# A change to a kernel

A Trainium2 kernel in raw Bass. Each change is traced through the code before it is run; then its result is given, and at the end why.

## The inputs

From the reference program:

~~~python
kernel_name = 'mk_xattn_ffn_d1_seqx_r8_2634f3'
~~~

The reference program's inputs, by name, type and shape:

~~~text
x: float32 [32, 56, 256]
ctx_2048: float32 [32, 1500, 256]
mask_BxS2_bf1: bool [32, 1500]
L0_xattn_Wq: float32 [256, 256]
L0_xattn_Wk: float32 [256, 64]
L0_xattn_Wv: float32 [256, 64]
L0_xattn_Wo: float32 [256, 256]
L0_ffn_gate_w: float32 [256, 32]
L0_ffn_wg: float32 [32, 256, 96]
L0_ffn_wu: float32 [32, 256, 96]
L0_ffn_wd: float32 [32, 96, 256]
L0_ffn_sg: float32 [256, 192]
L0_ffn_su: float32 [256, 192]
L0_ffn_sd: float32 [192, 256]
~~~

## The kernel

This version passes the check below. Parts that the changes do not touch are left out, as marked.

~~~python
from contextlib import ExitStack
import numpy as np
import concourse.bass as bass
from concourse import mybir
F32 = mybir.dt.float32
BF16 = mybir.dt.bfloat16
U8 = mybir.dt.uint8
F32R = mybir.dt.float32r
ALU = mybir.AluOpType
ACT = mybir.ActivationFunctionType
AX_X = mybir.AxisListType.X
B, NQ, D = 32, 56, 256
NK = 1500
G, J, DH = 4, 4, 16
H = G * J
T = B * NQ
NT = T // 128
BLK = 448
NBLK = T // BLK
E, TOPK, FE, FS = 32, 6, 96, 192
HID = E * FE + FS
NH = -(-HID // 128)
HP = NH * 128
EPS = 1e-5
THIRD = [(0, 512), (512, 512), (1024, NK - 1024)]
CHUNK = [(c, min(128, NK - c)) for c in range(0, NK, 128)]
NC = len(CHUNK)
QH = H * NQ
TQ = 2 * NQ
NU = 3 * 2 * G
# ... lines 31 to 51 left out
    last = sum(cost[w[0]] for w in work) - UNITS_END
    order, done, n = [], 0, 0
# ... lines 54 to 63 left out
UNITS_BEGIN, UNITS_END, UNITS_BURST = 80, 330, 2
KV_STEPS = (2, 6, 10)
ORDER = batch_order()
QBANDS = [0, 0, 0, 1, 1, 2]
NBAND = len(QBANDS)
BANDS = NBAND * DH
EXTRA = BANDS
MASKROW = EXTRA + 12
ROWS = MASKROW + 1
MASKED = -2.0 ** 100
VSTEPS = [1, 2, 4]
UP = list(range(16, 32)) * 2
CREDIT = 2
def _dram_in(nc, name, shape, dt):
    return nc.dram_tensor(name, shape, dt, kind="ExternalInput").ap()
def build(nc, x_nat, x_tr, ctx_tr, mask, w_q, w_kv, w_o, gate_w, w_moe, c_ident, c_identb, c_krows,
          c_qrows, c_sel, out_tr):
    ctx = ExitStack()
    with ctx:
        def sb(name, shape, dt, scope=ctx):
            return scope.enter_context(nc.sbuf_tensor(name, shape, dt))
        def sem(name):
            return ctx.enter_context(nc.semaphore(name))
        ident = sb("ident", [128, 128], F32)
        identb = sb("identb", [128, 128], BF16)
        wq = sb("wq", [128, 2, D], F32)
        wkv = sb("wkv", [128, 2, 128], F32)
        wo = sb("wo", [128, J, D], F32)
        gate = sb("gate", [128, 2, E], F32)
        resid = sb("resid", [128, 2, T], F32)
        attn = sb("attn", [128, J, T], F32)
        stats = sb("stats", [128, NT, 6], F32)
        mv = sb("mv", [128, NT, 2], F32)
        var = sb("var", [128, NT], F32)
        std = sb("std", [128, NT], F32)
        rstd = sb("rstd", [128, NT], F32)
        newt = sb("newt", [128, NT], F32)
        warm = sb("warm", [1, 2], F32)
        att = ExitStack()
        qst = sb("qst", [ROWS, H, T], BF16, att)
# ... lines 104 to 123 left out
        xnat = attn_flat[:, 0:NT * D].rearrange("p (n d) -> p n d", d=D)
        xnT = attn_flat[:, NT * D:NT * D + 2 * T].rearrange("p (h t) -> p h t", h=2)
# ... lines 126 to 128 left out
        att.close()
        wmoe = sb("wmoe", [128, NH, 6, 128], F32)
        assert NH * 6 * 128 * 4 <= H * T * 2 + 2 * 2 * NK * 4
        x1nat, x2T = xnat, xnT
        score = sb("score", [128, NT, E + 2], F32)
        top8 = sb("top8", [128, NT, 8], F32)
        rest = sb("rest", [128, NT, E + 2], F32)
        chosen = sb("chosen", [128, NT, E], F32)
        wsum = sb("wsum", [128, NT], F32)
        wrec = sb("wrec", [128, NT], F32)
        cres = sb("cres", [128, NT, E], F32)
        cparts = sb("cparts", [128, NT, 3 * E], BF16)
        combine = sb("combine", [3 * E + 1, T], BF16)
        sel = sb("sel", [3 * E + 1, HP], BF16)
        silu = [sb(f"silu{p}", [128, BLK], F32) for p in range(2)]
        gated = sb("gated", [128, BLK], F32)
        hid = sb("hid", [128, BLK], F32)
        x2p = [sb(f"x2p{a}", [128, 2, T], F32R) for a in range(2)]
        hidp = [[sb(f"hidp{p}{a}", [128, BLK], F32R) for a in range(2)] for p in range(2)]
        wgup = [[sb(f"wgup{p}{a}", [128, 4, 128], F32R) for a in range(2)] for p in range(2)]
        wdp = [[sb(f"wdp{p}{a}", [128, 2, 128], F32R) for a in range(2)] for p in range(2)]
        stp = [ctx.enter_context(nc.psum_tensor(f"stp{p}", [128, 2, 512], F32)) for p in range(2)]
        sbk = [ctx.enter_context(nc.psum_tensor(f"sbk{p}", [128, 512], F32)) for p in range(2)]
        obk = ctx.enter_context(nc.psum_tensor("obk", [128, 512], F32))
        misc = ctx.enter_context(nc.psum_tensor("misc", [128, 512], F32))
        sbkb = sbk[0][:, :].bitcast(BF16)
        qbank = [stp[0][:, 0, :], stp[0][:, 1, :], stp[1][:, 0, :], stp[1][:, 1, :]]
        k_parts = nc.dram_tensor("k_parts", (2, 3, DH * G, NK), BF16, kind="Internal").ap()
        q_parts = nc.dram_tensor("q_parts", (2, 128, 3, T), BF16, kind="Internal").ap()
        mask_bias = nc.dram_tensor("mask_bias", (B, NK), BF16, kind="Internal").ap()
# ... lines 159 to 168 left out
        vec = sem("vec")
        var_done = sem("var_done")
        std_done = sem("std_done")
        xn_done = sem("xn_done")
        xt_ready = sem("xt_ready")
        xt_done = sem("xt_done")
# ... lines 175 to 198 left out
        norm_step = sem("norm_step")
        y_ready = sem("y_ready")
        res_done = sem("res_done")
        x1t_ready = sem("x1t_ready")
        x1_done = sem("x1_done")
        lg_ready = sem("lg_ready")
        score_done = sem("score_done")
        cp_done = sem("cp_done")
        ct_ready = sem("ct_ready")
        ct_done = sem("ct_done")
        sel_in = sem("sel_in")
        NWP = 4
        WP = [(n * NH // NWP, (n + 1) * NH // NWP) for n in range(NWP)]
        w_in = [sem(f"w_in{n}") for n in range(NWP)]
        gu_ready = sem("gu_ready")
        x2_high = sem("x2_high")
        x2_cut = sem("x2_cut")
        gu_cut = [sem("gu_high"), sem("gu_low")]
        d_cut = [sem("d_high"), sem("d_low")]
        silu_done = sem("silu_done")
# ... lines 219 to 223 left out
        def first_batch(part):
            part(-2, -1, 0, kv=True)
        def over_batches(eng, part):
            part(-1, -1, 1, kv=True, turn=True)
            part(-1, -1, 1, nxt=True)
            part(0, 0, 0, now=True, nxt=True, turn=True, kv=True)
            part(1, 0, 1, now=True, nxt=True, turn=True, kv=True, end=True)
            with eng.Fori(1, B // 2 - 1) as i:
                for p in range(2):
                    part(2 * i + p, i, p, now=True, nxt=True, turn=True, kv=True, end=True)
            part(B - 2, B // 2 - 1, 0, now=True, nxt=True, turn=True, end=True)
            part(B - 1, B // 2 - 1, 1, now=True, end=True)
            part(B, B // 2, 0, end=True)
        def included(now, nxt, turn, kv, end):
            has = {"st": now, "pv": now, "u": nxt, "qb": nxt, "mx": nxt, "kv": kv, "last": end, "o": end}
            return [w for w in ORDER if (turn if w == ("vt", 2) else kv if w[0] == "vt" else has[w[0]])]
        def wait_weights(eng, k):
            for n, (a, _) in enumerate(WP):
                if k == a:
                    eng.wait_ge(w_in[n], 16)
        @block.sync
        def _(sync):
            def load_kvin(p):
                sync.dma_start(kvin[p][:, :, :], ctx_tr[p].rearrange("(h p) k -> p h k", p=128)) \
                    .then_inc(kvin_in[p], 16)
            sync.dma_start(maskin, mask).then_inc(mask_in, 16)
            sync.dma_start(xnat, x_nat.rearrange("(n p) d -> p n d", p=128)).then_inc(x_in, 16)
            sync.dma_start(ident[:, :], c_ident).then_inc(wkv_in, 16)
            sync.dma_start(wkv[:, :, :], w_kv.rearrange("(h p) n -> p h n", p=128)).then_inc(wkv_in, 16)
            load_kvin(0)
# ... lines 254 to 286 left out
            def row(a, r):
                return a[bass.ds(r, 1), :]
            def load_ctx(r, n):
                sync.wait_ge(kv_ready, 3 * (r - 1))
                src = ctx_tr[bass.ds(r, 1)].rearrange("o (h p) k -> p (o h) k", p=128)
                sync.dma_start(kvin[n][:, :, :], src).then_inc(kvin_in[n], 16)
# ... lines 293 to 317 left out
        def _(pe):
            def turn(src, n, banks, ready, before, base):
                pe.wait_ge(before, base + 2 * n + 2)
                if n >= 2:
                    pe.wait_ge(xt_done, base // 2 + n - 1)
                for a in range(2):
                    for h in range(2):
                        mm = pe.transpose(banks[n % 2][:, h * 256 + a * 128:h * 256 + a * 128 + 128],
                                          src[:, 2 * n + a, h * 128:h * 128 + 128], ident[:, :])
                mm.then_inc(ready, 1)
            def scores(b, p, c):
                k0, ks = CHUNK[c]
                if c == 0:
                    pe.wait_ge(qmax_done, b + 1)
                pe.wait_ge(exp_done, NC * b + c - 1 + CREDIT)
                for g in range(G):
                    mm = pe.matmul(stp[c % 2][0:ks, g // 2, (g % 2) * 224:(g % 2) * 224 + 224],
                                   kst[p][:, g, k0:k0 + ks], qb[p][:, g * 224:g * 224 + 224], start=True, stop=True)
                mm.then_inc(st_ready, 1)
# ... lines 337 to 359 left out
            def project(b, i, p, t, h):
                k0, ks = THIRD[t]
                if h == 0:
                    if not isinstance(b, int) or b or t:
                        pe.wait_ge(v_done, 4 * b + (VSTEPS[t - 1] if t else 0))
                    if t == 0:
                        pe.wait_ge(kvin_in[p], 16 * (i + 1))
                mm = pe.matmul(misc[:, 0:ks], wkv[:, h, :], kvin[p][:, h, k0:k0 + ks], start=(h == 0), stop=(h == 1))
                if h == 1:
                    mm.then_inc(kv_ready, 1)
            def turn_v(b, p, t):
                pe.wait_ge(kv_out, 2 * (3 * b + t) + 2)
                for a in range(4):
                    ks = CHUNK[4 * t + a][1]
                    mm = pe.transpose(misc[0:ks, a * 128:a * 128 + 128],
                                      kvf[(p + t) % 2][:, a * 128:a * 128 + ks], ident[:, :])
                mm.then_inc(vt_ready, 1)
            def turn_max(b):
                pe.wait_ge(nmax_step, 5 * (b + 1))
                for q in range(2 * G):
                    mm = pe.transpose(sbkb[EXTRA:EXTRA + 3, q * TQ:q * TQ + TQ], nparts[:, q, :],
                                      identb[0:TQ, 0:TQ])
                mm.then_inc(nmaxT_ready, 1)
# ... lines 383 to 402 left out
            for n in range(NT // 2):
                turn(xnat, n, sbk, xt_ready, xn_done, 0)
            pe.wait_ge(xt_done, NT // 2)
            pe.wait_ge(wq_in, 16)
            for m in range(2):
                for t in range(NBLK):
                    if m:
                        pe.wait_ge(q_out, 2 * (NBLK * (m - 1) + t + 1))
                    for h in range(2):
                        mm = pe.matmul(qbank[t][:, 0:BLK], wq[:, h, m * 128:m * 128 + 128],
                                       xnT[:, h, bass.ds(t * BLK, BLK)], start=(h == 0), stop=(h == 1))
                    mm.then_inc(q_ready, 1)
            pe.wait_ge(q_out, 4 * NBLK)
            pe.wait_ge(small_in, 48)
            pe.wait_ge(rows_in, 48)
            over_batches(pe, part)
            for t in range(NBLK):
                pe.wait_ge(norm_step, 4 * B)
                if t >= 2:
                    pe.wait_ge(res_done, t - 1)
                for h in range(2):
                    for j in range(J):
                        mm = pe.matmul(stp[t % 2][:, h, 0:BLK], wo[:, j, h * 128:h * 128 + 128],
                                       attn[:, j, bass.ds(t * BLK, BLK)], start=(j == 0), stop=(j == J - 1))
                mm.then_inc(y_ready, 1)
            pe.wait_ge(res_done, NBLK)
            for n in range(NT // 2):
                if n >= 2:
                    pe.wait_ge(x1_done, n - 1)
                for a in range(2):
                    for h in range(2):
                        c0 = (2 * n + a) * 128
                        mm = pe.transpose(sbk[n % 2][:, a * 256 + h * 128:a * 256 + h * 128 + 128],
                                          resid[:, h, c0:c0 + 128], ident[:, :])
                mm.then_inc(x1t_ready, 1)
            pe.wait_ge(x1_done, NT // 2)
            for n in range(NT // 2):
                turn(x1nat, n, sbk, xt_ready, xn_done, NT)
            pe.wait_ge(xt_done, NT)
            for n in range(NT):
                for h in range(2):
                    mm = pe.matmul(misc[:, n * E:n * E + E], x2T[:, h, n * 128:n * 128 + 128], gate[:, h, :],
                                   start=(h == 0), stop=(h == 1))
            mm.then_inc(lg_ready, 1)
            pe.wait_ge(cp_done, 1)
            pe.wait_ge(score_done, 1)
            combT = [obk[:, :].bitcast(BF16), misc[:, :].bitcast(BF16)]
            for n in range(NT):
                mm = pe.transpose(combT[n // 8][0:3 * E, n % 8 * 128:n % 8 * 128 + 128], cparts[:, n, :], identb[:, :])
            mm.then_inc(ct_ready, 1)
            pe.wait_ge(ct_done, 2)
            pe.wait_ge(sel_in, 16)
            pe.wait_ge(x2_cut, NT // 2)
            PARTS = [(0, 0), (0, 1), (1, 0)]
            def down(s, k):
                pe.wait_ge(hid_step, 4 * s + 4)
                pe.wait_ge(d_cut[1], s + 1)
                for h in range(2):
                    for n, (a, z) in enumerate(PARTS):
                        mm = pe.matmul([obk, misc][h][:, 0:BLK], wdp[k % 2][a][:, h, :], hidp[k % 2][z][:, :],
                                       start=(k == 0 and n == 0), stop=(k == NH - 1 and n == 2))
                mm.then_inc(down_done, 1)
            def tiles(t, first):
                for k in range(NH):
                    s = NH * t + k
# ... lines 468 to 488 left out
        def _(act):
            act.wait_ge(ones_set, 1)
            for n in range(CREDIT):
                nc.scalar.activation(warm[:, n:n + 1], warm[:, n:n + 1], ACT.Exp).then_inc(exp_done, 1)
            act.wait_ge(var_done, 1)
            nc.scalar.activation(std[:, :], var[:, :], ACT.Sqrt).then_inc(std_done, 1)
            def take_v(b, p, t):
                act.wait_ge(vt_ready, 3 * b + t + 1)
                for a, z, ks in ([(0, 4, 128)] if t < 2 else [(0, 3, 128), (3, 4, CHUNK[-1][1])]):
                    nc.scalar.copy(vaug[p][0:ks, 4 * t + a:4 * t + z, :, 0:DH],
                                          misc[0:ks, :].rearrange("k (c w g d) -> k c w g d", w=2, g=G, d=DH)
                                          [:, a:z, 1]).then_inc(v_done, 1)
            def part(b, i, p, now=False, nxt=False, turn=False, kv=False, end=False):
                for w in included(now, nxt, turn, kv, end):
                    if w[0] == "st":
                        c = w[1]
                        ks = CHUNK[c][1]
                        act.wait_ge(st_ready, NC * b + c + 1)
                        nc.scalar.activation(probs[c % 2][0:ks, :].rearrange("k (a n) -> k a n", a=2),
                                             stp[c % 2][0:ks, :, 0:448], ACT.Exp).then_inc(exp_done, 1)
                    elif w[0] == "vt" and w[1] == 2:
                        take_v(b + 1, (p + 1) % 2, 2)
                    elif w[0] == "vt":
                        take_v(b + 2, p, w[1])
                    elif w[0] == "kv" and w[2] == 1:
# ... lines 514 to 523 left out
                        nc.scalar.copy(kvf[n][:, 0:ts], misc[:, 0:ts]).then_inc(kv_out, 1)
            act.wait_ge(ones_set, 4)
            first_batch(part)
            for n in range(NT // 2):
                act.wait_ge(xt_ready, n + 1)
                nc.scalar.copy(xnT[:, :, n * 256:n * 256 + 256],
                               sbk[n % 2][:, :].rearrange("p (h t) -> p h t", h=2)).then_inc(xt_done, 1)
            for k in range(2 * NBLK):
                m, t = divmod(k, NBLK)
                act.wait_ge(q_ready, k + 1)
                nc.scalar.mul(qparts[m][:, 0, t * BLK:t * BLK + BLK], qbank[t][:, 0:BLK], DH ** -0.5) \
                    .then_inc(q_out, 1)
                if k >= 2:
                    act.wait_ge(q_cut, 3 * (k - 1))
                nc.scalar.mul(qf[k % 2][:, :], qbank[t][:, 0:BLK], DH ** -0.5).then_inc(q_out, 1)
            over_batches(act, part)
            for n in range(NT // 2):
                act.wait_ge(x1t_ready, n + 1)
                nc.scalar.copy(x1nat[:, 2 * n:2 * n + 2, :],
                               sbk[n % 2][:, :].rearrange("p (a d) -> p a d", a=2)).then_inc(x1_done, 1)
            act.wait_ge(var_done, 2)
            nc.scalar.activation(std[:, :], var[:, :], ACT.Sqrt).then_inc(std_done, 1)
            for n in range(NT // 2):
                act.wait_ge(xt_ready, NT // 2 + n + 1)
                nc.scalar.copy(x2p[0][:, :, n * 256:n * 256 + 256],
                               sbk[n % 2][:, :].rearrange("p (h t) -> p h t", h=2)).then_inc(x2_high, 1)
                nc.scalar.copy(x2T[:, :, n * 256:n * 256 + 256],
                               sbk[n % 2][:, :].rearrange("p (h t) -> p h t", h=2)).then_inc(xt_done, 1)
            act.wait_ge(lg_ready, 1)
            nc.scalar.activation(score[:, :, 0:E], misc[:, 0:NT * E].rearrange("p (n e) -> p n e", e=E),
                                 ACT.Sigmoid).then_inc(score_done, 1)
            def cut_gu(k):
                nc.scalar.copy(wgup[k % 2][0][:, :, :], wmoe[:, k, 0:4, :]).then_inc(gu_cut[0], 1)
            def cut_d(k):
                nc.scalar.copy(wdp[k % 2][0][:, :, :], wmoe[:, k, 4:6, :]).then_inc(d_cut[0], 1)
            def tiles(t, first):
                for k in range(NH):
                    act.wait_ge(gu_ready, NH * t + k + 1)
                    nc.scalar.activation(silu[k % 2][:, :], stp[k % 2][:, 0, 0:BLK], ACT.Silu).then_inc(silu_done, 1)
                    if first:
                        wait_weights(act, k + 2)
                    cut_gu((k + 2) % NH)
                    if not (first and k == 0):
                        cut_d((k - 1) % NH)
            wait_weights(act, 0)
            cut_gu(0)
            cut_gu(1)
# ... lines 571 to 576 left out
        def _(pool):
# ... lines 578 to 581 left out
            def take_q(b, p):
                nc.gpsimd.tensor_tensor(qs[p][:, :].rearrange("r (h q) -> r h q", h=H), qst[:, :, bass.ds(b * NQ, NQ)],
                                        zero[:, :].unsqueeze(2).to_broadcast([ROWS, H, NQ]), ALU.add) \
                    .then_inc(qs_done, 1)
            def part(b, i, p, now=False, nxt=False, turn=False, kv=False, end=False):
                for t in range(3 if kv else 0):
# ... lines 588 to 595 left out
                    nc.gpsimd.tensor_tensor(kparts[n][:, 1, 0:ts], kvf[n][0:64, 0:ts], kparts[n][:, 0, 0:ts],
                                            ALU.subtract).then_inc(k_cut, 1)
                    pool.wait_ge(k_cut, 3 * k + 2)
                    nc.gpsimd.tensor_tensor(kparts[n][:, 2, 0:ts], kres[:, 0:ts], kparts[n][:, 1, 0:ts],
                                            ALU.subtract).then_inc(k_cut, 1)
                    if now and t == 1:
                        pool.wait_ge(st_ready, NC * b + 1)
                        pool.wait_ge(qb_done, b + 1)
                        take_q(b + 2, p)
                if nxt and not now:
                    pool.wait_ge(ones_set, 4)
                    pool.wait_ge(rows_in, 48)
                    pool.wait_ge(qst_in, 16 * 2 * NBAND)
                    take_q(0, 0)
                    take_q(1, 1)
            first_batch(part)
            over_batches(pool, part)
            for n in range(NT // 2):
                pool.wait_ge(xt_done, NT // 2 + n + 1)
                c = slice(n * 256, n * 256 + 256)
                nc.gpsimd.tensor_tensor(x2p[1][:, :, c], x2T[:, :, c], x2p[0][:, :, c], ALU.subtract) \
                    .then_inc(x2_cut, 1)
            def cut_gu(s, k):
                pool.wait_ge(gu_cut[0], s + 1)
                nc.gpsimd.tensor_tensor(wgup[k % 2][1][:, :, :], wmoe[:, k, 0:4, :], wgup[k % 2][0][:, :, :],
                                        ALU.subtract).then_inc(gu_cut[1], 1)
            def cut_d(s, k):
                pool.wait_ge(d_cut[0], s + 1)
                nc.gpsimd.tensor_tensor(wdp[k % 2][1][:, :, :], wmoe[:, k, 4:6, :], wdp[k % 2][0][:, :, :],
                                        ALU.subtract).then_inc(d_cut[1], 1)
            def tiles(t, first):
                for k in range(NH):
                    s = NH * t + k
                    if first:
                        wait_weights(pool, k + 2)
                    cut_gu(s + 2, (k + 2) % NH)
                    if not (first and k == 0):
                        cut_d(s - 1, (k - 1) % NH)
# ... lines 634 to 641 left out
        def _(dve):
            step = [0]
            def own(ins):
                ins.then_inc(vec, 1)
                step[0] += 1
                return step[0]
            dve.wait_ge(mask_in, 16)
            nc.vector.tensor_scalar(maskb, maskin, -1.0, -MASKED, ALU.add, ALU.mult) \
                .then_inc(mask_cut, 1)
            def layer_norm(x, turn):
                for n in range(NT):
                    last = own(nc.vector.bn_stats(stats[:, n, :], x[:, n, :]))
                dve.wait_ge(vec, last)
                for n in range(NT):
                    last = own(nc.vector.bn_aggr(mv[:, n, :], stats[:, n, :]))
                dve.wait_ge(vec, last)
                nc.vector.tensor_scalar(var[:, :], mv[:, :, 1], EPS, None, ALU.add).then_inc(var_done, 1)
                dve.wait_ge(std_done, turn)
                dve.wait_ge(vec, own(nc.vector.reciprocal(rstd[:, :], std[:, :])))
                dve.wait_ge(vec, own(nc.vector.tensor_tensor(newt[:, :], rstd[:, :], rstd[:, :], ALU.mult)))
                dve.wait_ge(vec, own(nc.vector.tensor_tensor(newt[:, :], newt[:, :], var[:, :], ALU.mult)))
                dve.wait_ge(vec, own(nc.vector.tensor_scalar(newt[:, :], newt[:, :], -0.5, 1.5, ALU.mult, ALU.add)))
                dve.wait_ge(vec, own(nc.vector.tensor_tensor(rstd[:, :], rstd[:, :], newt[:, :], ALU.mult)))
                for n in range(NT):
                    nc.vector.tensor_scalar(x[:, n, :], x[:, n, :], mv[:, n, 0:1], rstd[:, n:n + 1],
                                            ALU.subtract, ALU.mult).then_inc(xn_done, 1)
            dve.wait_ge(x_in, 16)
            layer_norm(xnat, 1)
            for k in range(2 * NBLK):
                m, t = divmod(k, NBLK)
                q = qparts[m][:, :, t * BLK:t * BLK + BLK]
                dve.wait_ge(q_out, 2 * (k + 1))
                nc.vector.tensor_tensor(qres[:, :], qf[k % 2][:, :], q[:, 0], ALU.subtract).then_inc(q_cut, 1)
                dve.wait_ge(q_cut, 3 * k + 1)
                nc.vector.tensor_copy(q[:, 1], qres[:, :]).then_inc(q_cut, 1)
                dve.wait_ge(q_cut, 3 * k + 2)
                nc.vector.tensor_tensor(q[:, 2], qres[:, :], q[:, 1], ALU.subtract).then_inc(q_cut, 1)
                dve.wait_ge(q_cut, 3 * k + 3)
            nc.vector.memset(nmax[:, :], 0.0).then_inc(o_done, 1)
# ... lines 681 to 699 left out
            def finish(b, n):
                if n == 0:
                    dve.wait_ge(pv_ready, b + 1)
                    nc.vector.tensor_copy(attn[:, :, bass.ds(b * NQ, NQ)],
                                          obk[:, 0:224].rearrange("p (j q) -> p j q", j=J)).then_inc(norm_step, 1)
                    nc.vector.stream_shuffle(ssum, obk[:, 0:224], UP).then_inc(o_done, 1)
                elif n < 3:
                    if n == 1:
                        dve.wait_ge(o_done, b + 2)
                    c = slice((n - 1) * 112, n * 112)
                    nc.vector.reciprocal(srec[:, c], ssum[:, c]).then_inc(norm_step, 1)
                else:
                    o = attn[:, :, bass.ds(b * NQ, NQ)]
                    dve.wait_ge(norm_step, 4 * b + 3)
                    nc.vector.tensor_tensor(o, o, srec.rearrange("p (j q) -> p j q", j=J), ALU.mult) \
                        .then_inc(norm_step, 1)
            def part(b, i, p, now=False, nxt=False, turn=False, kv=False, end=False):
                bn = b + 1
                for w in included(now, nxt, turn, kv, end):
                    if w[0] == "u":
                        t, q = divmod(w[1], 2 * G)
                        dve.wait_ge(s_ready, NU * bn + w[1] + 1)
                        nc.vector.tensor_reduce(maxp[:, q, t:t + 1], sbk[w[1] % 2][0:TQ, 0:THIRD[t][1]], AX_X,
                                                ALU.max).then_inc(max_done, 1)
                    elif w[0] == "qb":
                        dve.wait_ge(qs_done, bn + 1)
# ... lines 726 to 731 left out
                        finish(b - 1, w[1])
            over_batches(dve, part)
            dve.wait_ge(resid_in, 16)
            for t in range(NBLK):
                dve.wait_ge(y_ready, t + 1)
                r = resid[:, :, bass.ds(t * BLK, BLK)]
                nc.vector.tensor_tensor(r, r, stp[t % 2][:, :, 0:BLK], ALU.add).then_inc(res_done, 1)
            dve.wait_ge(x1_done, NT // 2)
            layer_norm(x1nat, 2)
            own(nc.vector.memset(combine[3 * E:3 * E + 1, :], 1.0))
            dve.wait_ge(vec, own(nc.vector.memset(score[:, :, E:E + 2], 2.0)))
            dve.wait_ge(score_done, 1)
            for n in range(NT):
                last = own(nc.vector.max(top8[:, n, :], score[:, n, :]))
            dve.wait_ge(vec, last)
            for n in range(NT):
                last = own(nc.vector.match_replace(rest[:, n, :], top8[:, n, :], score[:, n, :], -1.0))
            own(nc.vector.tensor_reduce(wsum[:, :], top8[:, :, 2:8], AX_X, ALU.add))
            dve.wait_ge(vec, step[0])
            own(nc.vector.scalar_tensor_tensor(out=chosen[:, :, :], in0=rest[:, :, 0:E], scalar=0.0,
                                               in1=score[:, :, 0:E], op0=ALU.is_lt, op1=ALU.mult))
            dve.wait_ge(vec, own(nc.vector.tensor_scalar(wsum[:, :], wsum[:, :], 1e-20, None, ALU.add)))
            dve.wait_ge(vec, own(nc.vector.reciprocal(wrec[:, :], wsum[:, :])))
            dve.wait_ge(vec, own(nc.vector.tensor_tensor(chosen[:, :, :], chosen[:, :, :],
                                                         wrec[:, :].unsqueeze(2).to_broadcast([128, NT, E]), ALU.mult)))
            dve.wait_ge(vec, own(nc.vector.tensor_copy(cparts[:, :, 0:E], chosen[:, :, :])))
            dve.wait_ge(vec, own(nc.vector.tensor_tensor(cres[:, :, :], chosen[:, :, :], cparts[:, :, 0:E],
                                                         ALU.subtract)))
            dve.wait_ge(vec, own(nc.vector.tensor_copy(cparts[:, :, E:2 * E], cres[:, :, :])))
            nc.vector.tensor_tensor(cparts[:, :, 2 * E:3 * E], cres[:, :, :], cparts[:, :, E:2 * E], ALU.subtract) \
                .then_inc(cp_done, 1)
            dve.wait_ge(ct_ready, 1)
            for n, bank, w in [(0, obk, 1024), (1, misc, T - 1024)]:
                nc.vector.tensor_copy(combine[0:3 * E, n * 1024:n * 1024 + w],
                                      bank[:, :].bitcast(BF16)[0:3 * E, 0:w]).then_inc(ct_done, 1)
            dve.wait_ge(ct_done, 2)
            def output(t):
                dve.wait_ge(down_done, NH * (t + 1))
                for h in range(2):
                    r = resid[:, h, bass.ds(t * BLK, BLK)]
                    ins = nc.vector.tensor_tensor(r, r, [obk, misc][h][:, 0:BLK], ALU.add)
                    if h == 0:
                        ins.then_inc(vec, 1)
                ins.then_inc(out_done, 1)
            def tiles(t, first):
                for k in range(NH):
                    s = NH * t + k
                    dve.wait_ge(silu_done, s + 1)
                    nc.vector.tensor_tensor(gated[:, :], silu[k % 2][:, :], stp[k % 2][:, 1, 0:BLK],
                                            ALU.mult).then_inc(hid_step, 1)
                    dve.wait_ge(hid_step, 4 * s + 1)
                    nc.vector.tensor_tensor(hid[:, :], gated[:, :], sbk[k % 2][:, 0:BLK], ALU.mult) \
# ... lines 784 to 798 left out
def _bf16_parts(a):
    a = np.asarray(a, np.float64)
    parts = []
    for _ in range(3):
        h = a.astype(NP_BF16)
        parts.append(h)
        a = a - h.astype(np.float64)
    return parts
# ... lines 807 to 830 left out
def kernel(x, ctx_2048, mask_BxS2_bf1, L0_xattn_Wq, L0_xattn_Wk, L0_xattn_Wv, L0_xattn_Wo, L0_ffn_gate_w,
# ... lines 832 to 834 left out
    def f(a):
        return np.asarray(a)
    def wide(routed, shared):
        a = np.concatenate([f(routed).transpose(1, 0, 2).reshape(D, E * FE), f(shared)], 1)
        return np.pad(a, ((0, 0), (0, HP - HID)))
# ... lines 840 to 842 left out
    wo = np.pad(f(L0_xattn_Wo).reshape(G, J, DH, D).transpose(0, 2, 1, 3), ((0, 0), (0, DH), (0, 0), (0, 0)))
# ... lines 844 to 861 left out
    out = nc.dram_tensor("out_tr", (D, T), F32, kind="ExternalOutput").ap()
# ... lines 863 to 866 left out
~~~

## The check

Each version is built for the chip and then run in the instruction-level simulator with its race detector on. The run must end, and the outputs must be finite and agree with the reference within bounds. A version can fail by a data race, a semaphore race, a deadlock, NaN or inf, wrong values, a read of memory that it has not written, or a refusal by the build. The simulator fills memory that was never written with NaN and refuses most reads of bytes that still belong to an earlier tile.

## Change 1, to the kernel above

~~~diff
--- before.py
+++ after.py
@@ -17,6 +17,8 @@
 NT = T // 128
 BLK = 448
 NBLK = T // BLK
+TM = BLK // 4
+NM = T // TM
 E, TOPK, FE, FS = 32, 6, 96, 192
 HID = E * FE + FS
 NH = -(-HID // 128)
@@ -91,13 +93,17 @@
         wo = sb("wo", [128, J, D], F32)
         gate = sb("gate", [128, 2, E], F32)
         resid = sb("resid", [128, 2, T], F32)
-        attn = sb("attn", [128, J, T], F32)
-        stats = sb("stats", [128, NT, 6], F32)
-        mv = sb("mv", [128, NT, 2], F32)
-        var = sb("var", [128, NT], F32)
-        std = sb("std", [128, NT], F32)
-        rstd = sb("rstd", [128, NT], F32)
-        newt = sb("newt", [128, NT], F32)
+        attn_scope = ExitStack()
+        attn = sb("attn", [128, J, T], F32, attn_scope)
+        attn_scope.close()
+        x2parts = sb("x2parts", [128, 4, T], F32R)
+        x2p = [x2parts[:, 0:2, :], x2parts[:, 2:4, :]]
+        stats = sb("stats", [128, NM, 6], F32)
+        mv = sb("mv", [128, NM, 2], F32)
+        var = sb("var", [128, NM], F32)
+        std = sb("std", [128, NM], F32)
+        rstd = sb("rstd", [128, NM], F32)
+        newt = sb("newt", [128, NM], F32)
         warm = sb("warm", [1, 2], F32)
         att = ExitStack()
         qst = sb("qst", [ROWS, H, T], BF16, att)
@@ -129,21 +135,22 @@
         att.close()
         wmoe = sb("wmoe", [128, NH, 6, 128], F32)
         assert NH * 6 * 128 * 4 <= H * T * 2 + 2 * 2 * NK * 4
-        x1nat, x2T = xnat, xnT
-        score = sb("score", [128, NT, E + 2], F32)
-        top8 = sb("top8", [128, NT, 8], F32)
-        rest = sb("rest", [128, NT, E + 2], F32)
-        chosen = sb("chosen", [128, NT, E], F32)
-        wsum = sb("wsum", [128, NT], F32)
-        wrec = sb("wrec", [128, NT], F32)
-        cres = sb("cres", [128, NT, E], F32)
-        cparts = sb("cparts", [128, NT, 3 * E], BF16)
+        x1nat = sb("x1nat", [TM, NM, D], F32)
+        x2T = [sb(f"x2T{p}", [128, 2, BLK], F32) for p in range(2)]
+        score = sb("score", [TM, NM, E + 2], F32)
+        top8 = sb("top8", [TM, NM, 8], F32)
+        rest = sb("rest", [TM, NM, E + 2], F32)
+        chosen = sb("chosen", [TM, NM, E], F32)
+        wsum = sb("wsum", [TM, NM], F32)
+        wrec = sb("wrec", [TM, NM], F32)
+        share = sb("share", [TM, NM, E], F32)
+        cres = sb("cres", [TM, NM, E], F32)
+        cparts = sb("cparts", [TM, NM, 3 * E], BF16)
         combine = sb("combine", [3 * E + 1, T], BF16)
         sel = sb("sel", [3 * E + 1, HP], BF16)
         silu = [sb(f"silu{p}", [128, BLK], F32) for p in range(2)]
         gated = sb("gated", [128, BLK], F32)
         hid = sb("hid", [128, BLK], F32)
-        x2p = [sb(f"x2p{a}", [128, 2, T], F32R) for a in range(2)]
         hidp = [[sb(f"hidp{p}{a}", [128, BLK], F32R) for a in range(2)] for p in range(2)]
         wgup = [[sb(f"wgup{p}{a}", [128, 4, 128], F32R) for a in range(2)] for p in range(2)]
         wdp = [[sb(f"wdp{p}{a}", [128, 2, 128], F32R) for a in range(2)] for p in range(2)]
@@ -201,9 +208,15 @@
         res_done = sem("res_done")
         x1t_ready = sem("x1t_ready")
         x1_done = sem("x1_done")
+        x2n_done = sem("x2n_done")
+        x2t_ready = sem("x2t_ready")
+        x2_high = sem("x2_high")
+        x2T_done = sem("x2T_done")
+        x2_cut = sem("x2_cut")
         lg_ready = sem("lg_ready")
         score_done = sem("score_done")
-        cp_done = sem("cp_done")
+        chosen_done = sem("chosen_done")
+        cp_step = sem("cp_step")
         ct_ready = sem("ct_ready")
         ct_done = sem("ct_done")
         sel_in = sem("sel_in")
@@ -211,8 +224,6 @@
         WP = [(n * NH // NWP, (n + 1) * NH // NWP) for n in range(NWP)]
         w_in = [sem(f"w_in{n}") for n in range(NWP)]
         gu_ready = sem("gu_ready")
-        x2_high = sem("x2_high")
-        x2_cut = sem("x2_cut")
         gu_cut = [sem("gu_high"), sem("gu_low")]
         d_cut = [sem("d_high"), sem("d_low")]
         silu_done = sem("silu_done")
@@ -237,6 +248,9 @@
         def included(now, nxt, turn, kv, end):
             has = {"st": now, "pv": now, "u": nxt, "qb": nxt, "mx": nxt, "kv": kv, "last": end, "o": end}
             return [w for w in ORDER if (turn if w == ("vt", 2) else kv if w[0] == "vt" else has[w[0]])]
+        def turned_shares(t):
+            bank = [stp[1][:, 1, :], stp[1][:, 1, :], sbk[0][:, :], sbk[1][:, :]][t]
+            return bank.bitcast(BF16)[0:3 * E, 0:BLK]
         def wait_weights(eng, k):
             for n, (a, _) in enumerate(WP):
                 if k == a:
@@ -416,43 +430,74 @@
             pe.wait_ge(small_in, 48)
             pe.wait_ge(rows_in, 48)
             over_batches(pe, part)
-            for t in range(NBLK):
-                pe.wait_ge(norm_step, 4 * B)
-                if t >= 2:
-                    pe.wait_ge(res_done, t - 1)
+            def project_out(t):
                 for h in range(2):
+                    if t:
+                        pe.wait_ge(res_done, 2 * t - 1 + h)
                     for j in range(J):
-                        mm = pe.matmul(stp[t % 2][:, h, 0:BLK], wo[:, j, h * 128:h * 128 + 128],
-                                       attn[:, j, bass.ds(t * BLK, BLK)], start=(j == 0), stop=(j == J - 1))
-                mm.then_inc(y_ready, 1)
-            pe.wait_ge(res_done, NBLK)
-            for n in range(NT // 2):
-                if n >= 2:
-                    pe.wait_ge(x1_done, n - 1)
-                for a in range(2):
+                        mm = pe.matmul(stp[0][:, h, 0:BLK], wo[:, j, h * 128:h * 128 + 128],
+                                       attn[:, j, t * BLK:t * BLK + BLK], start=(j == 0), stop=(j == J - 1))
+                    mm.then_inc(y_ready, 1)
+            def turn_x1(t):
+                pe.wait_ge(res_done, 2 * (t + 1))
+                if t:
+                    pe.wait_ge(x1_done, 2 * t)
+                for a in range(4):
                     for h in range(2):
-                        c0 = (2 * n + a) * 128
-                        mm = pe.transpose(sbk[n % 2][:, a * 256 + h * 128:a * 256 + h * 128 + 128],
-                                          resid[:, h, c0:c0 + 128], ident[:, :])
+                        c0 = t * BLK + a * TM
+                        mm = pe.transpose(sbk[a // 2][0:TM, a % 2 * 256 + h * 128:a % 2 * 256 + h * 128 + 128],
+                                          resid[:, h, c0:c0 + TM], ident[:, :])
                 mm.then_inc(x1t_ready, 1)
-            pe.wait_ge(x1_done, NT // 2)
-            for n in range(NT // 2):
-                turn(x1nat, n, sbk, xt_ready, xn_done, NT)
-            pe.wait_ge(xt_done, NT)
-            for n in range(NT):
-                for h in range(2):
-                    mm = pe.matmul(misc[:, n * E:n * E + E], x2T[:, h, n * 128:n * 128 + 128], gate[:, h, :],
-                                   start=(h == 0), stop=(h == 1))
-            mm.then_inc(lg_ready, 1)
-            pe.wait_ge(cp_done, 1)
-            pe.wait_ge(score_done, 1)
-            combT = [obk[:, :].bitcast(BF16), misc[:, :].bitcast(BF16)]
-            for n in range(NT):
-                mm = pe.transpose(combT[n // 8][0:3 * E, n % 8 * 128:n % 8 * 128 + 128], cparts[:, n, :], identb[:, :])
-            mm.then_inc(ct_ready, 1)
-            pe.wait_ge(ct_done, 2)
+            def turn_x2(t):
+                pe.wait_ge(x2n_done, 4 * (t + 1))
+                if t:
+                    pe.wait_ge(x2T_done, 2 * t)
+                for a in range(4):
+                    for h in range(2):
+                        mm = pe.transpose([obk, misc][h][:, a * TM:a * TM + TM],
+                                          x1nat[:, 4 * t + a, h * 128:h * 128 + 128], ident[0:TM, 0:TM])
+                mm.then_inc(x2t_ready, 1)
+            def route(t):
+                pe.wait_ge(x2T_done, 2 * (t + 1))
+                for a in range(4):
+                    for h in range(2):
+                        n = 4 * t + a
+                        mm = pe.matmul(stp[1][0:TM, 0, n * E:n * E + E], x2T[t % 2][:, h, a * TM:a * TM + TM],
+                                       gate[:, h, :], start=(h == 0), stop=(h == 1))
+                mm.then_inc(lg_ready, 1)
+            def turn_shares(t):
+                pe.wait_ge(cp_step, 5 * (t + 1))
+                for a in range(4):
+                    mm = pe.transpose(turned_shares(t)[:, a * TM:a * TM + TM], cparts[:, 4 * t + a, :],
+                                      identb[0:TM, 0:TM])
+                mm.then_inc(ct_ready, 1)
+            pe.wait_ge(norm_step, 4 * B)
+            project_out(0)
+            project_out(1)
+            turn_x1(0)
+            project_out(2)
+            turn_x1(1)
+            turn_x2(0)
+            route(0)
+            project_out(3)
+            turn_x1(2)
+            turn_x2(1)
+            route(1)
+            turn_shares(0)
+            turn_x1(3)
+            turn_x2(2)
+            route(2)
+            turn_shares(1)
+            turn_x2(3)
+            route(3)
+            pe.wait_ge(x1_done, 2 * NBLK)
+            turn_shares(2)
+            turn_shares(3)
+            pe.wait_ge(score_done, NBLK)
+            pe.wait_ge(ct_done, NBLK)
+            pe.wait_ge(res_done, 2 * NBLK)
             pe.wait_ge(sel_in, 16)
-            pe.wait_ge(x2_cut, NT // 2)
+            pe.wait_ge(x2_cut, NBLK)
             PARTS = [(0, 0), (0, 1), (1, 0)]
             def down(s, k):
                 pe.wait_ge(hid_step, 4 * s + 4)
@@ -491,7 +536,7 @@
             for n in range(CREDIT):
                 nc.scalar.activation(warm[:, n:n + 1], warm[:, n:n + 1], ACT.Exp).then_inc(exp_done, 1)
             act.wait_ge(var_done, 1)
-            nc.scalar.activation(std[:, :], var[:, :], ACT.Sqrt).then_inc(std_done, 1)
+            nc.scalar.activation(std[:, 0:NT], var[:, 0:NT], ACT.Sqrt).then_inc(std_done, 1)
             def take_v(b, p, t):
                 act.wait_ge(vt_ready, 3 * b + t + 1)
                 for a, z, ks in ([(0, 4, 128)] if t < 2 else [(0, 3, 128), (3, 4, CHUNK[-1][1])]):
@@ -537,21 +582,53 @@
                     act.wait_ge(q_cut, 3 * (k - 1))
                 nc.scalar.mul(qf[k % 2][:, :], qbank[t][:, 0:BLK], DH ** -0.5).then_inc(q_out, 1)
             over_batches(act, part)
-            for n in range(NT // 2):
-                act.wait_ge(x1t_ready, n + 1)
-                nc.scalar.copy(x1nat[:, 2 * n:2 * n + 2, :],
-                               sbk[n % 2][:, :].rearrange("p (a d) -> p a d", a=2)).then_inc(x1_done, 1)
-            act.wait_ge(var_done, 2)
-            nc.scalar.activation(std[:, :], var[:, :], ACT.Sqrt).then_inc(std_done, 1)
-            for n in range(NT // 2):
-                act.wait_ge(xt_ready, NT // 2 + n + 1)
-                nc.scalar.copy(x2p[0][:, :, n * 256:n * 256 + 256],
-                               sbk[n % 2][:, :].rearrange("p (h t) -> p h t", h=2)).then_inc(x2_high, 1)
-                nc.scalar.copy(x2T[:, :, n * 256:n * 256 + 256],
-                               sbk[n % 2][:, :].rearrange("p (h t) -> p h t", h=2)).then_inc(xt_done, 1)
-            act.wait_ge(lg_ready, 1)
-            nc.scalar.activation(score[:, :, 0:E], misc[:, 0:NT * E].rearrange("p (n e) -> p n e", e=E),
-                                 ACT.Sigmoid).then_inc(score_done, 1)
+            def take_x1(t):
+                act.wait_ge(x1t_ready, t + 1)
+                for a in range(2):
+                    nc.scalar.copy(x1nat[:, 4 * t + 2 * a:4 * t + 2 * a + 2, :],
+                                   sbk[a][0:TM, :].rearrange("p (a d) -> p a d", a=2)).then_inc(x1_done, 1)
+            def root(t):
+                c = slice(4 * t, 4 * t + 4)
+                act.wait_ge(var_done, t + 2)
+                nc.scalar.activation(std[0:TM, c], var[0:TM, c], ACT.Sqrt).then_inc(std_done, 1)
+            def take_x2(t):
+                act.wait_ge(x2t_ready, t + 1)
+                if t >= 2:
+                    act.wait_ge(lg_ready, t - 1)
+                    act.wait_ge(x2_cut, t - 1)
+                for h in range(2):
+                    nc.scalar.copy(x2T[t % 2][:, h, :], [obk, misc][h][:, 0:BLK]).then_inc(x2T_done, 1)
+                act.wait_ge(x2T_done, 2 * (t + 1))
+                for h in range(2):
+                    nc.scalar.copy(x2p[0][:, h, t * BLK:t * BLK + BLK], x2T[t % 2][:, h, :]).then_inc(x2_high, 1)
+            def take_scores(t):
+                act.wait_ge(lg_ready, t + 1)
+                nc.scalar.activation(score[:, 4 * t:4 * t + 4, 0:E],
+                                     stp[1][0:TM, 0, 4 * t * E:4 * (t + 1) * E].rearrange("p (n e) -> p n e", e=E),
+                                     ACT.Sigmoid).then_inc(score_done, 1)
+            def take_shares(t):
+                act.wait_ge(ct_ready, t + 1)
+                nc.scalar.copy(combine[0:3 * E, t * BLK:t * BLK + BLK], turned_shares(t)).then_inc(ct_done, 1)
+            take_x1(0)
+            root(0)
+            take_x1(1)
+            root(1)
+            take_x2(0)
+            take_scores(0)
+            take_x1(2)
+            root(2)
+            take_x2(1)
+            take_scores(1)
+            take_shares(0)
+            take_x1(3)
+            root(3)
+            take_x2(2)
+            take_scores(2)
+            take_shares(1)
+            take_x2(3)
+            take_scores(3)
+            take_shares(2)
+            take_shares(3)
             def cut_gu(k):
                 nc.scalar.copy(wgup[k % 2][0][:, :, :], wmoe[:, k, 0:4, :]).then_inc(gu_cut[0], 1)
             def cut_d(k):
@@ -610,11 +687,24 @@
                     take_q(1, 1)
             first_batch(part)
             over_batches(pool, part)
-            for n in range(NT // 2):
-                pool.wait_ge(xt_done, NT // 2 + n + 1)
-                c = slice(n * 256, n * 256 + 256)
-                nc.gpsimd.tensor_tensor(x2p[1][:, :, c], x2T[:, :, c], x2p[0][:, :, c], ALU.subtract) \
+            for t in range(NBLK):
+                c = slice(t * BLK, t * BLK + BLK)
+                pool.wait_ge(x2_high, 2 * (t + 1))
+                nc.gpsimd.tensor_tensor(x2p[1][:, :, c], x2T[t % 2][:, :, :], x2p[0][:, :, c], ALU.subtract) \
                     .then_inc(x2_cut, 1)
+                n = slice(4 * t, 4 * t + 4)
+                w = wrec[:, n].unsqueeze(2).to_broadcast([TM, 4, E])
+                pool.wait_ge(chosen_done, t + 1)
+                nc.gpsimd.tensor_tensor(share[:, n], chosen[:, n], w, ALU.mult).then_inc(cp_step, 1)
+                pool.wait_ge(cp_step, 5 * t + 1)
+                nc.gpsimd.tensor_copy(cparts[:, n, 0:E], share[:, n]).then_inc(cp_step, 1)
+                pool.wait_ge(cp_step, 5 * t + 2)
+                nc.gpsimd.tensor_tensor(cres[:, n], share[:, n], cparts[:, n, 0:E], ALU.subtract).then_inc(cp_step, 1)
+                pool.wait_ge(cp_step, 5 * t + 3)
+                nc.gpsimd.tensor_copy(cparts[:, n, E:2 * E], cres[:, n]).then_inc(cp_step, 1)
+                pool.wait_ge(cp_step, 5 * t + 4)
+                nc.gpsimd.tensor_tensor(cparts[:, n, 2 * E:3 * E], cres[:, n], cparts[:, n, E:2 * E], ALU.subtract) \
+                    .then_inc(cp_step, 1)
             def cut_gu(s, k):
                 pool.wait_ge(gu_cut[0], s + 1)
                 nc.gpsimd.tensor_tensor(wgup[k % 2][1][:, :, :], wmoe[:, k, 0:4, :], wgup[k % 2][0][:, :, :],
@@ -648,25 +738,27 @@
             dve.wait_ge(mask_in, 16)
             nc.vector.tensor_scalar(maskb, maskin, -1.0, -MASKED, ALU.add, ALU.mult) \
                 .then_inc(mask_cut, 1)
-            def layer_norm(x, turn):
-                for n in range(NT):
-                    last = own(nc.vector.bn_stats(stats[:, n, :], x[:, n, :]))
+            def layer_norm(x, rows, tiles, turn, done):
+                c = slice(tiles[0], tiles[-1] + 1)
+                r = slice(0, rows)
+                for n in tiles:
+                    last = own(nc.vector.bn_stats(stats[r, n, :], x[:, n, :]))
                 dve.wait_ge(vec, last)
-                for n in range(NT):
-                    last = own(nc.vector.bn_aggr(mv[:, n, :], stats[:, n, :]))
+                for n in tiles:
+                    last = own(nc.vector.bn_aggr(mv[r, n, :], stats[r, n, :]))
                 dve.wait_ge(vec, last)
-                nc.vector.tensor_scalar(var[:, :], mv[:, :, 1], EPS, None, ALU.add).then_inc(var_done, 1)
+                nc.vector.tensor_scalar(var[r, c], mv[r, c, 1], EPS, None, ALU.add).then_inc(var_done, 1)
                 dve.wait_ge(std_done, turn)
-                dve.wait_ge(vec, own(nc.vector.reciprocal(rstd[:, :], std[:, :])))
-                dve.wait_ge(vec, own(nc.vector.tensor_tensor(newt[:, :], rstd[:, :], rstd[:, :], ALU.mult)))
-                dve.wait_ge(vec, own(nc.vector.tensor_tensor(newt[:, :], newt[:, :], var[:, :], ALU.mult)))
-                dve.wait_ge(vec, own(nc.vector.tensor_scalar(newt[:, :], newt[:, :], -0.5, 1.5, ALU.mult, ALU.add)))
-                dve.wait_ge(vec, own(nc.vector.tensor_tensor(rstd[:, :], rstd[:, :], newt[:, :], ALU.mult)))
-                for n in range(NT):
-                    nc.vector.tensor_scalar(x[:, n, :], x[:, n, :], mv[:, n, 0:1], rstd[:, n:n + 1],
-                                            ALU.subtract, ALU.mult).then_inc(xn_done, 1)
+                dve.wait_ge(vec, own(nc.vector.reciprocal(rstd[r, c], std[r, c])))
+                dve.wait_ge(vec, own(nc.vector.tensor_tensor(newt[r, c], rstd[r, c], rstd[r, c], ALU.mult)))
+                dve.wait_ge(vec, own(nc.vector.tensor_tensor(newt[r, c], newt[r, c], var[r, c], ALU.mult)))
+                dve.wait_ge(vec, own(nc.vector.tensor_scalar(newt[r, c], newt[r, c], -0.5, 1.5, ALU.mult, ALU.add)))
+                dve.wait_ge(vec, own(nc.vector.tensor_tensor(rstd[r, c], rstd[r, c], newt[r, c], ALU.mult)))
+                for n in tiles:
+                    nc.vector.tensor_scalar(x[:, n, :], x[:, n, :], mv[r, n, 0:1], rstd[r, n:n + 1],
+                                            ALU.subtract, ALU.mult).then_inc(done, 1)
             dve.wait_ge(x_in, 16)
-            layer_norm(xnat, 1)
+            layer_norm(xnat, 128, range(NT), 1, xn_done)
             for k in range(2 * NBLK):
                 m, t = divmod(k, NBLK)
                 q = qparts[m][:, :, t * BLK:t * BLK + BLK]
@@ -732,39 +824,45 @@
                         finish(b - 1, w[1])
             over_batches(dve, part)
             dve.wait_ge(resid_in, 16)
-            for t in range(NBLK):
-                dve.wait_ge(y_ready, t + 1)
-                r = resid[:, :, bass.ds(t * BLK, BLK)]
-                nc.vector.tensor_tensor(r, r, stp[t % 2][:, :, 0:BLK], ALU.add).then_inc(res_done, 1)
-            dve.wait_ge(x1_done, NT // 2)
-            layer_norm(x1nat, 2)
             own(nc.vector.memset(combine[3 * E:3 * E + 1, :], 1.0))
             dve.wait_ge(vec, own(nc.vector.memset(score[:, :, E:E + 2], 2.0)))
-            dve.wait_ge(score_done, 1)
-            for n in range(NT):
-                last = own(nc.vector.max(top8[:, n, :], score[:, n, :]))
-            dve.wait_ge(vec, last)
-            for n in range(NT):
-                last = own(nc.vector.match_replace(rest[:, n, :], top8[:, n, :], score[:, n, :], -1.0))
-            own(nc.vector.tensor_reduce(wsum[:, :], top8[:, :, 2:8], AX_X, ALU.add))
-            dve.wait_ge(vec, step[0])
-            own(nc.vector.scalar_tensor_tensor(out=chosen[:, :, :], in0=rest[:, :, 0:E], scalar=0.0,
-                                               in1=score[:, :, 0:E], op0=ALU.is_lt, op1=ALU.mult))
-            dve.wait_ge(vec, own(nc.vector.tensor_scalar(wsum[:, :], wsum[:, :], 1e-20, None, ALU.add)))
-            dve.wait_ge(vec, own(nc.vector.reciprocal(wrec[:, :], wsum[:, :])))
-            dve.wait_ge(vec, own(nc.vector.tensor_tensor(chosen[:, :, :], chosen[:, :, :],
-                                                         wrec[:, :].unsqueeze(2).to_broadcast([128, NT, E]), ALU.mult)))
-            dve.wait_ge(vec, own(nc.vector.tensor_copy(cparts[:, :, 0:E], chosen[:, :, :])))
-            dve.wait_ge(vec, own(nc.vector.tensor_tensor(cres[:, :, :], chosen[:, :, :], cparts[:, :, 0:E],
-                                                         ALU.subtract)))
-            dve.wait_ge(vec, own(nc.vector.tensor_copy(cparts[:, :, E:2 * E], cres[:, :, :])))
-            nc.vector.tensor_tensor(cparts[:, :, 2 * E:3 * E], cres[:, :, :], cparts[:, :, E:2 * E], ALU.subtract) \
-                .then_inc(cp_done, 1)
-            dve.wait_ge(ct_ready, 1)
-            for n, bank, w in [(0, obk, 1024), (1, misc, T - 1024)]:
-                nc.vector.tensor_copy(combine[0:3 * E, n * 1024:n * 1024 + w],
-                                      bank[:, :].bitcast(BF16)[0:3 * E, 0:w]).then_inc(ct_done, 1)
-            dve.wait_ge(ct_done, 2)
+            def add_attention(t):
+                for h in range(2):
+                    dve.wait_ge(y_ready, 2 * t + h + 1)
+                    r = resid[:, h, t * BLK:t * BLK + BLK]
+                    nc.vector.tensor_tensor(r, r, stp[0][:, h, 0:BLK], ALU.add).then_inc(res_done, 1)
+            def norm(t):
+                dve.wait_ge(x1_done, 2 * (t + 1))
+                layer_norm(x1nat, TM, range(4 * t, 4 * t + 4), t + 2, x2n_done)
+            def choose(t):
+                c = slice(4 * t, 4 * t + 4)
+                dve.wait_ge(score_done, t + 1)
+                for n in range(4 * t, 4 * t + 4):
+                    last = own(nc.vector.max(top8[:, n, :], score[:, n, :]))
+                dve.wait_ge(vec, last)
+                total = own(nc.vector.tensor_reduce(wsum[:, c], top8[:, c, 2:8], AX_X, ALU.add))
+                for n in range(4 * t, 4 * t + 4):
+                    last = own(nc.vector.match_replace(rest[:, n, :], top8[:, n, :], score[:, n, :], -1.0))
+                dve.wait_ge(vec, total)
+                total = own(nc.vector.tensor_scalar(wsum[:, c], wsum[:, c], 1e-20, None, ALU.add))
+                dve.wait_ge(vec, total)
+                total = own(nc.vector.reciprocal(wrec[:, c], wsum[:, c]))
+                dve.wait_ge(vec, total)
+                nc.vector.scalar_tensor_tensor(out=chosen[:, c, :], in0=rest[:, c, 0:E], scalar=0.0,
+                                               in1=score[:, c, 0:E], op0=ALU.is_lt, op1=ALU.mult) \
+                    .then_inc(chosen_done, 1)
+            add_attention(0)
+            add_attention(1)
+            norm(0)
+            add_attention(2)
+            norm(1)
+            choose(0)
+            add_attention(3)
+            norm(2)
+            choose(1)
+            norm(3)
+            choose(2)
+            choose(3)
             def output(t):
                 dve.wait_ge(down_done, NH * (t + 1))
                 for h in range(2):
~~~

### Trace

Step 1, the diff in order.
- Constants: `TM = BLK // 4` is 112, `NM = T // TM` is 16.
- `attn` gets a scope that closes at once; `x2parts` [128,4,T] F32R takes its place; stats, mv, var, std, rstd, newt grow from 14 to 16 columns.
- `x1nat` and two `x2T` get own buffers; routing buffers become [112,16,...]; `share` is new; the old `x2p` goes.
- Semaphores: `x2n_done`, `x2t_ready`, `x2T_done`, `chosen_done`, `cp_step` are new; `cp_done` goes.
- `turned_shares`: stp[1] bank 1 for t=0,1, sbk[0] for 2, sbk[1] for 3.
- PE, ACT, Pool and DVE tails: four 448-token blocks, interleaved.

Step 2, space. `attn` and `x2parts` are both 4*1792*4 = 28672 bytes. Small statistics grow by about 104 bytes. After `wmoe`, old routing buffers came to about 14.2 KB plus 28672 for `x2p`; the new ones are 16384 + 7168 for x1nat and x2T plus about 17.8 KB. The late region shrinks by about 1.5 KB, so its total does not grow.

Step 3. Does writing x2p destroy attn that PE still reads? x2p[0] overlays attn j=0,1, x2p[1] overlays j=2,3, column for column. `take_x2(t)` writes columns t*448 onward only after `x2t_ready` t+1, which follows x2n_done 4(t+1), x1_done 2(t+1), x1t_ready t+1, res_done 2(t+1) and y_ready 2t+2. That last one is the completion of `project_out(t)`, the only reader of those columns on PE. While project_out(3) runs, x2p block 0 may be written: columns 0–447 against 1344–1791. Disjoint. Pool's write to x2p[1] comes later still, after x2_high.

Step 4, stp[0]. project_out(1) waits res_done 1 for h=0 and 2 for h=1; add_attention(0) increments exactly in that order. For t=3 the values are 5 and 6, from add_attention(2). Each bank is rewritten only after its read.

Step 5, sbk in the x1 turn. turn_x1(1) waits res_done 4 and x1_done 2; take_x1(0) gives two increments, one per bank. turn_x1(3) waits x1_done 6. Shapes: input [128,112], output [112,128], columns a%2*256+h*128; `take_x1` reads the same layout. First use of sbk follows norm_step 4*B, which DVE issues after its last maxima.

Step 6, obk and misc. turn_x2(t) transposes [112,128] with `ident[0:TM, 0:TM]` into [128,112], four per bank, 448 fp32 columns, within 2 KiB. For t>0 it waits x2T_done 2t, the two copies of t-1. The last earlier obk readers are the copy and shuffle of `finish`; `dve.wait_ge(o_done, b + 2)` precedes the final norm_step.

Step 7, x2T's two slots. take_x2(2) reuses slot 0 and waits lg_ready 1 and x2_cut 1, so PE and Pool are done; x2_cut 1 itself needed both x2_high copies. take_x2(3) waits 2 and 2.

Step 8. route(t+1) writes the bank that `take_scores(t)` reads, and it has no score_done wait: is that a bank collision? route(1) waits x2T_done 4, given by take_x2(1). On ACT, take_scores(0) stands before take_x2(1). The Trainium skill's PSUM page states that the ScalarE queue is strict FIFO, so the increment comes after that read. The same holds for 1 before 2 and 2 before 3. Start flags clear bits but keep the data of finished groups. Columns reach 512, exactly one bank.

Step 9, turned shares. turn_shares(1) reuses stp[1] bank 1; no ct_done wait stands there. PE is past route(2), needing x2T_done 6 from take_x2(2), which ACT runs after take_shares(0). Closed by ACT order. Blocks 2 and 3 use sbk after `pe.wait_ge(x1_done, 2 * NBLK)`. The bf16 runs are 112 long, start at multiples of 224 bytes and have unit step, which satisfies the skill's PSUM rule for two-byte transposes.

Step 10, DVE `choose`. Is `rest` complete when `chosen` reads it? The first `total` precedes the four match_replace counts, but the next (tensor_scalar) is numbered after them, so waiting on it requires every earlier vec increment. The reciprocal's total then covers wrec. The first wait, on the reduction, has later increments of the same in-order engine outstanding; those cannot stand in for it ahead of it. The tile's max values are waited for through `last`.

Step 11, Pool. x2_high 2(t+1) precedes the subtraction; chosen_done t+1 covers chosen and wrec. cp_step runs 5t+1 to 5t+4 between dependent operations, and PE waits 5(t+1). All operands are SBUF, as GpSimd requires.

Step 12, norms. Tile 0..3 gives x2n_done 4. var_done and std_done start at 1 from the first norm; root(0) waits var_done 2 and DVE std_done 2; block 3 uses 5 and 5. The first norm covers 14 columns, the ACT root 0:NT. All columns read were written.

Step 13, the cycle search. DVE add 0, add 1 need P0, P1; norm 0 needs turn_x1(0) and root(0); add 2 needs P2, which needs res_done 4. norm 1 follows turn_x1(1). choose 0 needs turn_x2(0), route(0), take_scores(0), none asking DVE for more. add 3 follows P3, which needs res_done 6. norm 2 needs turn_x1(2); choose 1 needs route(1). turn_shares(0) needs Pool t=0, supplied by choose 0. Then turn_x1(3), norm 3, turn_x2(2), route(2), choose 2. turn_shares(1) needs choose 1 only. turn_x2(3), route(3), choose 3, shares 2 and 3 close the chain. No cycle.

Step 14, memsets moved forward. They write memory of the closed att scope without the y_ready wait. DVE already waited pv_ready B, after which PE's probs and values are consumed and ACT and Pool inputs were consumed before. The combine row is complete before res_done, and PE waits res_done 8.

Step 15, moved addresses. `sel` moves some 27 KB further into the old att area. Its DMA's wait is among left-out lines, so which buffers it was ordered against cannot be settled. `wmoe` stays at its place and size.

Step 16, entry to tiles. PE waits score_done 4, ct_done 4, res_done 8, x2_cut 4. These free stp, sbk, obk and misc, the last two through x2_high and x2T_done.

Step 17, weighing. No printed line yields a fault. The riskiest new access is x2p laid over attn while later blocks are still projected, closed by `pe.wait_ge(res_done, 2 * (t + 1))` and the column match. The residual risk is the unseen wait before the `sel` load. The forecast is a pass.

Verdict before the run: it passes the check (chance of passing: 77 in 100).

### Result

The version passed the check.

## Why change 1 passed

A near version read memory that it had not written, or went out of bounds:

~~~text
RuntimeError: Attempt to read data for sbuf tensor var (id: 17) accessed memory that's partially uninitialized
~~~

From that version to this one:

~~~diff
--- before.py
+++ after.py
@@ -249,4 +249,7 @@
             has = {"st": now, "pv": now, "u": nxt, "qb": nxt, "mx": nxt, "kv": kv, "last": end, "o": end}
             return [w for w in ORDER if (turn if w == ("vt", 2) else kv if w[0] == "vt" else has[w[0]])]
+        def turned_shares(t):
+            bank = [stp[1][:, 1, :], stp[1][:, 1, :], sbk[0][:, :], sbk[1][:, :]][t]
+            return bank.bitcast(BF16)[0:3 * E, 0:BLK]
         def wait_weights(eng, k):
             for n, (a, _) in enumerate(WP):
@@ -466,10 +469,7 @@
                 pe.wait_ge(cp_step, 5 * (t + 1))
                 for a in range(4):
-                    c0 = t * BLK + a * TM
-                    mm = pe.transpose(combT(c0), cparts[:, 4 * t + a, :], identb[0:TM, 0:TM])
+                    mm = pe.transpose(turned_shares(t)[:, a * TM:a * TM + TM], cparts[:, 4 * t + a, :],
+                                      identb[0:TM, 0:TM])
                 mm.then_inc(ct_ready, 1)
-            def combT(c0):
-                n, c = divmod(c0, T // 2)
-                return [stp[1][:, 1, :], sbk[0][:, :]][n].bitcast(BF16)[0:3 * E, c:c + TM]
             pe.wait_ge(norm_step, 4 * B)
             project_out(0)
@@ -537,5 +537,5 @@
                 nc.scalar.activation(warm[:, n:n + 1], warm[:, n:n + 1], ACT.Exp).then_inc(exp_done, 1)
             act.wait_ge(var_done, 1)
-            nc.scalar.activation(std[:, :], var[:, :], ACT.Sqrt).then_inc(std_done, 1)
+            nc.scalar.activation(std[:, 0:NT], var[:, 0:NT], ACT.Sqrt).then_inc(std_done, 1)
             def take_v(b, p, t):
                 act.wait_ge(vt_ready, 3 * b + t + 1)
@@ -608,9 +608,6 @@
                                      ACT.Sigmoid).then_inc(score_done, 1)
             def take_shares(t):
-                n, c = divmod(t * BLK, T // 2)
                 act.wait_ge(ct_ready, t + 1)
-                nc.scalar.copy(combine[0:3 * E, t * BLK:t * BLK + BLK],
-                               [stp[1][:, 1, :], sbk[0][:, :]][n].bitcast(BF16)[0:3 * E, c:c + BLK]) \
-                    .then_inc(ct_done, 1)
+                nc.scalar.copy(combine[0:3 * E, t * BLK:t * BLK + BLK], turned_shares(t)).then_inc(ct_done, 1)
             take_x1(0)
             root(0)
~~~

Change 1 widens `var` and `std` from 14 to 16 columns, `[128, NM]`, while the pre-attention norm still has only `NT` = 14 tiles. On that first pass `layer_norm(xnat, 128, range(NT), 1, xn_done)` fills `var[r, c]` for columns 0 to 13 only. The Sqrt that follows reads `var[:, 0:NT]`, exactly the columns written.

The near version kept `var[:, :]` there and read all 16 columns, two of them unwritten. Its message names `var` as "partially uninitialized", which matches that line. The rule comes from the check and its message: most reads may cover only written bytes. In the later norms `root(t)` reads rows `0:TM` of its own four columns, those that DVE has just written.

The near version also put the turned shares of blocks 2 and 3 in one bank, `sbk[0]`. PE's transposes for block 3 had no wait on ACT's read of block 2. Its run stopped before that point, so this hazard is not run. Here `turned_shares` gives block 3 `sbk[1]`; blocks 0 and 1 still share a bank, ordered through `x2T_done` 6, which ACT reaches after `take_shares(0)`.

The trace in hindsight. The forecast was right. Step 12 decided it: 14 columns are written and `0:NT` is read. Step 9 closed the one bank reuse between turned shares that remains, that of blocks 0 and 1; the reuse that the near version left open, that of blocks 2 and 3, is absent from this version.

Step 2, "grow by about 104 bytes": 48 for `stats`, 16 for `mv` and 8 for each of four others make 96.

Step 15, "`wmoe` stays at its place": only relative to `qst`; the growth of the small statistics, declared before the att scope, moves both.

Step 15 left the `sel` load's wait to left-out lines, and step 14 guessed that the moved memsets land in the closed att scope. The pass reports no race at either place in the simulator; on a chip neither is run.

To carry over. When a change widens a buffer shared by two phases with different tile counts, check every whole-buffer read in the earlier phase against the columns that phase writes. When several blocks share a PSUM bank, find the wait that puts each block's read before the next block's write.
